# A change to a kernel

A Trainium2 kernel in raw Bass. Each change is traced through the code before it is run; then its result is given, and at the end why.

## The inputs

From the reference program:

~~~python
kernel_name = 'mk_cond_resid_d2_seqx_r2_5f345b'
_drawn_inputs = setup_inputs
def setup_inputs(seed: int=0):
    np.random.seed(seed)
    _w = jnp.asarray
    def _rec_inputs():
        import jax
        import jax.numpy as jnp
        _rk = jax.random.key(seed)
        x = -7.109e-05 + 0.9999 * jax.random.normal(jax.random.fold_in(_rk, 1), (128, 128, 1024), jnp.float32)
        _lenS = 128 - jax.random.randint(jax.random.fold_in(_rk, 7), (128,), 0, max(1, 128 // 4) + 1, jnp.int32)
        _lenS2 = 128 - jax.random.randint(jax.random.fold_in(_rk, 8), (128,), 0, max(1, 128 // 4) + 1, jnp.int32)
        itok_B_1_198 = jax.random.randint(jax.random.fold_in(_rk, 11), (128,), 1, 199, jnp.int32)
        itok_B_0_6 = jax.random.randint(jax.random.fold_in(_rk, 12), (128,), 0, 7, jnp.int32)
        return (x, itok_B_1_198, itok_B_0_6)
    x, itok_B_1_198, itok_B_0_6 = _rec_inputs()
    def _L0_cond_setup():
        import jax, jax.numpy as jnp
        import numpy as np
        B, C, T = (128, 128, 1024)
        S, D = (200, 128)
        key = jax.random.key(seed)
        k1, k2, k3 = jax.random.split(key, 3)
        x = jax.random.normal(k1, (B, C, T), dtype=jnp.float32)
        conditions = jax.random.randint(k2, (B,), 0, S, dtype=jnp.int64)
        weights = jax.random.normal(k3, (S, C, D), dtype=jnp.float32) / jnp.sqrt(jnp.float32(C))
        return {'x': x, 'conditions': conditions, 'weights': weights}
    _L0_cond_all = _L0_cond_setup()
    _L0_cond_in = {k: v for k, v in _L0_cond_all.items() if k in ('weights',)}
    del _L0_cond_all
    def _L1_cond_setup():
        import jax, jax.numpy as jnp
        import numpy as np
        B, T, D_IN, D_OUT = (16, 1024, 1024, 1024)
        N_ADAPTERS, RANK = (8, 16)
        key = jax.random.key(seed)
        k_x, k_w, k_a, k_b, k_s, k_idx = jax.random.split(key, 6)
        x = jax.random.normal(k_x, (B, T, D_IN), dtype=jnp.float32)
        W = jax.random.normal(k_w, (D_OUT, D_IN), dtype=jnp.float32) * (1.0 / np.sqrt(D_IN))
        A = jax.random.normal(k_a, (N_ADAPTERS, RANK, D_IN), dtype=jnp.float32) * 0.02
        Bm = jax.random.normal(k_b, (N_ADAPTERS, D_OUT, RANK), dtype=jnp.float32) * 0.02
        scalings = jnp.ones((N_ADAPTERS,), dtype=jnp.float32)
        adapter_idx = jax.random.randint(k_idx, (B,), 0, N_ADAPTERS, dtype=jnp.int32)
        return {'x': x, 'W': W, 'A': A, 'Bm': Bm, 'scalings': scalings, 'adapter_idx': adapter_idx}
    _L1_cond_all = _L1_cond_setup()
    _L1_cond_in = {k: v for k, v in _L1_cond_all.items() if k in ('W', 'A', 'Bm', 'scalings')}
    del _L1_cond_all
    return {'x': x, 'itok_B_1_198': itok_B_1_198, 'itok_B_0_6': itok_B_0_6, 'L0_cond_weights': _L0_cond_in['weights'], 'L1_cond_W': _L1_cond_in['W'], 'L1_cond_A': _L1_cond_in['A'], 'L1_cond_Bm': _L1_cond_in['Bm'], 'L1_cond_scalings': _L1_cond_in['scalings']}
def setup_inputs(seed=0):
    import zlib
    import numpy as np
    out = dict(_drawn_inputs(seed))
    spreads = {'L1_cond_scalings': (1.0, 0.2)}
    factors = {}
    for name, (base, spread) in spreads.items():
        noise = np.random.default_rng([zlib.crc32(name.encode()), seed]).standard_normal(out[name].shape)
        drawn = base * np.exp(spread * noise) if base else spread * noise
        out[name] = jnp.asarray(drawn.astype(out[name].dtype))
    for name, factor in factors.items():
        out[name] = (out[name] * factor).astype(out[name].dtype)
    return out
~~~

## The kernel

This version passes the check below.

~~~python
from contextlib import ExitStack
import concourse.bass as bass
from concourse import mybir
F32 = mybir.dt.float32
F32R = mybir.dt.float32r
I32 = mybir.dt.int32
ALU = mybir.AluOpType
AF = mybir.ActivationFunctionType
P = 128
HALF = 512
KH = 4
NPROD = 7
def bass_cond_then_lora(nc: bass.Bass, x_t, cond, adapter, cond_w, w_t, a_t, b_t, scalings, out):
    B, _, K, C = x_t.shape
    n_cond, _, D = cond_w.shape
    T, O = w_t.shape
    NA, _, _, R2 = a_t.shape
    R = R2 // 2
    NP = B // 2
    assert C == P and D == P and T == K * P and O == T and K == 2 * KH and O == 2 * HALF and NA * R == P
    assert B % 4 == 0 and R2 == 32
    CHUNKS = ((0, 0), (1, 1), (0, 1), (1, 0))
    Z11, Z22, Z12, Z21 = range(4)
    with ExitStack() as ctx:
        def sb(name, shape, dt):
            return ctx.enter_context(nc.sbuf_tensor(name, shape, dt))
        def psum(name):
            return ctx.enter_context(nc.psum_tensor(name, [P, 512], F32))
        def sem(name):
            return ctx.enter_context(nc.semaphore(name))
        w_parts = [sb(f"w_parts{s}", [P, 2, KH, HALF], F32R) for s in range(NPROD)]
        x_hi = [sb(f"x_hi{s}", [P, HALF], F32R) for s in range(NPROD)]
        x_lo = [sb(f"x_lo{s}", [P, HALF], F32R) for s in range(NPROD)]
        x_sum = [sb(f"x_sum{s}", [P, HALF], F32) for s in range(4)]
        x_raw0 = sb("x_raw0", [P, 2, K * C], F32)
        arena = sb("arena", [P, 9216], F32)
        m1 = sb("m1", [P, HALF], F32)
        m5 = sb("m5", [P, HALF], F32)
        u2 = sb("u2", [P, HALF], F32)
        z_parts = [sb(f"z_parts{s}", [P, 2, HALF], F32R) for s in range(2)]
        b_sel = [sb(f"b_sel{j}", [P, O], F32R) for j in range(2)]
        a_sel = [sb(f"a_sel{j}", [P, K, R2], F32) for j in range(2)]
        xa_t = [sb(f"xa_t{j}", [P, P], F32R) for j in range(2)]
        wc_raw = sb("wc_raw", [P, 2, D], F32)
        wc_hi = sb("wc_hi", [P, 2, D], F32R)
        wc_lo = sb("wc_lo", [P, 2, D], F32R)
        ident = sb("ident", [P, P], F32)
        scal = sb("scal", [P, 1], F32)
        cond_sb = sb("cond_sb", [1, B], I32)
        adapter_sb = sb("adapter_sb", [1, B], I32)
        b_scratch = nc.dram_tensor("b_scratch", (NA, R, 2, 3 * HALF), F32).ap()
        b_raw = arena[:, 0:1024]
        B11, B12, B22, B21 = (arena[:, 1024 + 2048 * q:1024 + 2048 * (q + 1)] for q in range(4))
        T1 = T2 = B11
        T3 = B12
        N4 = B21
        x_raw = (x_raw0[:, :, :], B22.rearrange("p (b t) -> p b t", b=2))
        out_sb = [arena[:, 512 * c:512 * (c + 1)] for c in range(4)]
        FIRST = (4, 5, 3, 6)
        RIGHT = (B11, T1, T2, B21, T3, B22, N4)
        def left(s, slot):
            lo, hi = x_raw[slot][:, 0, 0:HALF], x_raw[slot][:, 0, HALF:2 * HALF]
            return (lo, x_sum[0][:, :], x_sum[1][:, :], hi, x_sum[2][:, :], x_sum[3][:, :],
                    x_raw[slot][:, 1, HALF:2 * HALF])[s]
        def b_parts(c):
            if c == 2:
                return x_hi[2][:, :], x_lo[2][:, :]
            return z_parts[c][:, 0, :], z_parts[c][:, 1, :]
        a_ps = [psum(f"a_ps{s}") for s in range(2)]
        b_ps = psum("b_ps")
        d_ps = psum("d_ps")
        c_ps = psum("c_ps")
        xa_ps = psum("xa_ps")
        out_ps = [psum(f"out_ps{h}") for h in range(2)]
        BANK = (0, 1, 0, 2, 0, 1, 0)
        OPENS = (True, True, False, True, False, False, False)
        idx_loaded = sem("idx_loaded")
        x0_loaded = [sem(f"x0_loaded{s}") for s in range(4)]
        x_loaded = [sem(f"x_loaded{s}") for s in range(2)]
        wc_loaded = sem("wc_loaded")
        a_loaded = sem("a_loaded")
        b_sel_loaded = [sem(f"b_sel_loaded{j}") for j in range(2)]
        b11_loaded = [sem(f"b11_loaded{k}") for k in range(KH)]
        b21_loaded = [sem(f"b21_loaded{h}") for h in range(2)]
        b12_loaded = sem("b12_loaded")
        b22_loaded = sem("b22_loaded")
        b_loaded = sem("b_loaded")
        scal_loaded = sem("scal_loaded")
        b_saved = sem("b_saved")
        stored = [sem(f"stored{c}") for c in range(4)]
        zeros_set = sem("zeros_set")
        ident_ready = sem("ident_ready")
        eye_added = sem("eye_added")
        t_ready = sem("t_ready")
        w_hi_ready = sem("w_hi_ready")
        w_lo_ready = sem("w_lo_ready")
        b_diff = sem("b_diff")
        b_hi_ready = sem("b_hi_ready")
        b_lo_ready = sem("b_lo_ready")
        sum_ready = sem("sum_ready")
        x_hi_ready = sem("x_hi_ready")
        x_lo_ready = sem("x_lo_ready")
        x0_hi_ready = sem("x0_hi_ready")
        x0_lo_ready = sem("x0_lo_ready")
        first_done = sem("first_done")
        prod_done = sem("prod_done")
        xa_done = sem("xa_done")
        xa_hi_ready = sem("xa_hi_ready")
        xa_lo_ready = sem("xa_lo_ready")
        lr11_done = sem("lr11_done")
        lr12_done = sem("lr12_done")
        lr1_done = sem("lr1_done")
        m1_ready = sem("m1_ready")
        m5_ready = sem("m5_ready")
        u2_ready = sem("u2_ready")
        z_sum_ready = sem("z_sum_ready")
        z_hi_ready = sem("z_hi_ready")
        z_lo_ready = sem("z_lo_ready")
        wc_eye_added = sem("wc_eye_added")
        wc_hi_ready = sem("wc_hi_ready")
        wc_lo_ready = sem("wc_lo_ready")
        final_done = sem("final_done")
        out_act_ready = sem("out_act_ready")
        out_dve_ready = sem("out_dve_ready")
        block = ctx.enter_context(nc.Block())
        @block.sync
        def _(sp):
            def load_x(p, slot):
                sp.dma_start(x_raw[slot], x_t[bass.ds(2 * p, 2), :, :, :].rearrange("b p k c -> p b (k c)")
                             ).then_inc(x_loaded[slot], 16)
            def picks(p):
                conds, adapters = (
                    [sp.value_load(idx[0:1, bass.ds(2 * p + j, 1)], min_val=0, max_val=n - 1) for j in range(2)]
                    for idx, n in ((cond_sb, n_cond), (adapter_sb, NA)))
                return conds, adapters
            def load_wc(conds):
                for j in range(2):
                    sp.dma_start(wc_raw[:, j, :], cond_w[bass.ds(conds[j], 1), :, :].rearrange("s c d -> (s c) d")
                                 ).then_inc(wc_loaded, 16)
            def load_a(adapters):
                for j in range(2):
                    sp.dma_start(a_sel[j][:, :, :],
                                 a_t[bass.ds(adapters[j], 1), :, :, :].rearrange("a p k r -> (a p) k r")
                                 ).then_inc(a_loaded, 16)
            def load_b(adapters, j):
                rows = b_scratch[bass.ds(adapters[j], 1), :, :, j * HALF:j * HALF + O].rearrange("a r v o -> (a r v) o")
                for g in range(4):
                    sp.dma_start(b_sel[j][32 * g:32 * (g + 1), :].bitcast(F32), rows).then_inc(b_sel_loaded[j], 16)
            def held(value):
                return value if isinstance(value, int) else sp.snap(value)
            def store(row, c):
                h = CHUNKS[c][1]
                sp.dma_start(out[bass.ds(row, 1), :, h * HALF:(h + 1) * HALF].rearrange("b c t -> (b c) t"),
                             out_sb[c]).then_inc(stored[c], 16)
            def load_w(dst, k0, n, o0, landed):
                sp.dma_start(dst.rearrange("p (k o) -> p k o", k=n),
                             w_t[k0 * P:(k0 + n) * P, o0:o0 + HALF].rearrange("(k p) o -> p k o", p=P)
                             ).then_inc(landed, 16)
            def load_x0(s):
                j, h = s % 2, s // 2
                sp.dma_start(x_raw0[:, j, h * HALF:(h + 1) * HALF].rearrange("p (b k c) -> p b k c", b=1, k=KH),
                             x_t[j:j + 1, :, h * KH:(h + 1) * KH, :].rearrange("b p k c -> p b k c")
                             ).then_inc(x0_loaded[s], 16)
            load_x0(0)
            sp.dma_start(adapter_sb[:, :], adapter).then_inc(idx_loaded, 16)
            sp.dma_start(cond_sb[:, :], cond).then_inc(idx_loaded, 16)
            sp.dma_start(scal[:, :], scalings).then_inc(scal_loaded, 16)
            load_x0(1)
            load_x0(2)
            load_x0(3)
            sp.dma_start(b_raw, b_t).then_inc(b_loaded, 16)
            load_w(B21[:, 0:1024], KH, 2, 0, b21_loaded[0])
            load_w(B21[:, 1024:2048], KH + 2, 2, 0, b21_loaded[1])
            sp.wait_ge(idx_loaded, 32)
            conds, adapters = picks(0)
            load_a(adapters)
            load_w(B22, KH, KH, HALF, b22_loaded)
            load_w(B12, 0, KH, HALF, b12_loaded)
            load_wc(conds)
            sp.wait_ge(x0_lo_ready, 4)
            sp.wait_ge(xa_done, 1)
            load_x(1, 0)
            for c in range(3):
                for v, ready in enumerate((b_hi_ready, b_lo_ready)):
                    sp.wait_ge(ready, c + 1)
                    sp.dma_start(b_scratch[:, :, v, c * HALF:(c + 1) * HALF].rearrange("a r o -> (a r) o"),
                                 b_parts(c)[v].bitcast(F32)).then_inc(b_saved, 16)
            sp.wait_ge(b_saved, 96)
            load_b(adapters, 0)
            load_b(adapters, 1)
            def step(p, slot, loads_x=True, loads=True):
                if loads:
                    conds, adapters = picks(p + 1)
                row, before, before1 = held(2 * p), held(2 * p - 2), held(2 * p - 1)
                sp.wait_ge(out_act_ready, 2 * p)
                store(before1, Z22)
                if loads_x:
                    sp.wait_ge(x_lo_ready, 7 * p)
                    sp.wait_ge(xa_done, p + 1)
                    load_x(p + 2, slot)
                if loads:
                    if not loads_x:
                        sp.wait_ge(xa_done, p + 1)
                    load_a(adapters)
                sp.wait_ge(out_dve_ready, 2 * p)
                store(before, Z12)
                store(before1, Z21)
                if loads:
                    sp.wait_ge(wc_lo_ready, p + 1)
                    load_wc(conds)
                    sp.wait_ge(lr12_done, p + 1)
                    load_b(adapters, 0)
                    sp.wait_ge(lr1_done, p + 1)
                    load_b(adapters, 1)
                sp.wait_ge(out_act_ready, 2 * p + 1)
                store(row, Z11)
            conds, adapters = picks(1)
            load_a(adapters)
            sp.wait_ge(wc_lo_ready, 1)
            load_wc(conds)
            sp.wait_ge(lr12_done, 1)
            load_b(adapters, 0)
            sp.wait_ge(lr1_done, 1)
            load_b(adapters, 1)
            sp.wait_ge(out_act_ready, 1)
            store(0, Z11)
            sp.wait_ge(t_ready, 4)
            load_x(2, 1)
            step(1, 0)
            with sp.Fori(1, NP // 2 - 1) as i:
                step(2 * i, 1)
                step(2 * i + 1, 0)
            step(NP - 2, 1, loads_x=False)
            step(NP - 1, 0, loads_x=False, loads=False)
            sp.wait_ge(out_act_ready, 2 * NP)
            store(B - 1, Z22)
            sp.wait_ge(out_dve_ready, 2 * NP - 1)
            store(B - 2, Z12)
            sp.wait_ge(out_dve_ready, 2 * NP)
            store(B - 1, Z21)
            for c in range(4):
                sp.wait_ge(stored[c], 16 * NP)
        @block.tensor
        def _(pe):
            def product_step(s, slot, k):
                bank = (a_ps[slot], b_ps, c_ps)[BANK[s]]
                t = slice(k * C, (k + 1) * C)
                for lhs, v in ((x_hi, 0), (x_hi, 1), (x_lo, 0)):
                    mm = nc.tensor.matmul(bank[:, :], lhs[s][:, t], w_parts[s][:, v, k, :],
                                          start=OPENS[s] and k == 0 and v == 0 and lhs is x_hi,
                                          stop=k == KH - 1 and lhs is x_lo, skip_group_check=True)
                return mm
            def xa_product(p, slot):
                pe.wait_ge(a_loaded, 32 * (p + 1))
                for kk in range(KH):
                    for g in range(4):
                        j, k = g // 2, 2 * kk + g % 2
                        mm = nc.tensor.matmul(xa_ps[32 * g:32 * (g + 1), 0:C], a_sel[j][:, k, :],
                                              x_raw[slot][:, j, k * C:(k + 1) * C],
                                              start=kk == 0, stop=kk == KH - 1, skip_group_check=True)
                mm.then_inc(xa_done, 1)
            def low_rank(bank, j, half):
                return nc.tensor.matmul(bank[:, :], xa_t[j][:, :], b_sel[j][:, half * HALF:(half + 1) * HALF],
                                        start=False, stop=True, skip_group_check=True)
            def final(p, c):
                j = CHUNKS[c][0]
                pe.wait_ge(z_lo_ready, 4 * p + c + 1)
                zh, zl = z_parts[c % 2][:, 0, :], z_parts[c % 2][:, 1, :]
                o = out_ps[c % 2][:, :]
                nc.tensor.matmul(o, wc_hi[:, j, :], zh, start=True, stop=False)
                nc.tensor.matmul(o, wc_hi[:, j, :], zl, start=False, stop=False)
                nc.tensor.matmul(o, wc_lo[:, j, :], zh, start=False, stop=True).then_inc(final_done, 1)
            def first_product(bank, block, s, k, opens):
                t = slice(k * C, (k + 1) * C)
                for lhs, v in ((x_hi, 0), (x_hi, 1), (x_lo, 0)):
                    mm = nc.tensor.matmul(bank[:, :], lhs[FIRST[block]][:, t], w_parts[s][:, v, k, :],
                                          start=opens and k == 0 and v == 0 and lhs is x_hi, stop=False,
                                          skip_group_check=True)
                return mm
            def warm_up():
                pe.wait_ge(ident_ready, 1)
                for _ in range(10):
                    nc.tensor.matmul(xa_ps[:, 0:P], ident[:, :], ident[:, :], start=True, stop=True)
            def first_pair():
                for k in range(KH):
                    pe.wait_ge(w_lo_ready, k + 1)
                    if k == 0:
                        pe.wait_ge(x0_lo_ready, 1)
                    mm = first_product(a_ps[1], 0, 0, k, True)
                    if k == KH - 1:
                        mm.then_inc(first_done, 1)
                    if k == 0:
                        pe.wait_ge(x0_lo_ready, 2)
                    mm = first_product(a_ps[0], 1, 0, k, True)
                mm.then_inc(first_done, 1)
                for s in range(4):
                    pe.wait_ge(x0_loaded[s], 16)
                xa_product(0, 0)
                pe.wait_ge(x0_lo_ready, 4)
                for k in range(KH):
                    if k % 2 == 0:
                        pe.wait_ge(w_lo_ready, 5 + k // 2)
                    first_product(c_ps, 2, 3, k, True)
                    if k == 0:
                        pe.wait_ge(m5_ready, 1)
                    first_product(a_ps[0], 3, 3, k, False)
                for k in range(KH):
                    if k % 2 == 0:
                        pe.wait_ge(w_lo_ready, 7 + k // 2)
                    mm = first_product(b_ps, 2, 5, k, True)
                    if k == KH - 1:
                        mm.then_inc(first_done, 1)
                    mm = first_product(d_ps, 3, 5, k, True)
                mm.then_inc(first_done, 1)
                for bank, block in ((d_ps, 1), (b_ps, 0)):
                    for k in range(KH):
                        if k % 2 == 0:
                            pe.wait_ge(w_lo_ready, 9 + k // 2)
                        mm = first_product(bank, block, 1, k, False)
                    mm.then_inc(first_done, 1)
                pe.wait_ge(xa_lo_ready, 2)
                pe.wait_ge(b_sel_loaded[0], 64)
                low_rank(c_ps, 0, 0).then_inc(lr11_done, 1)
                pe.wait_ge(b_sel_loaded[1], 64)
                low_rank(d_ps, 1, 0)
                low_rank(a_ps[0], 1, 0)
                low_rank(a_ps[0], 1, 1).then_inc(lr1_done, 1)
                low_rank(b_ps, 0, 1).then_inc(lr12_done, 1)
            def step(p, slot, nth, second=False):
                def product(s, mid=None):
                    pe.wait_ge(x_lo_ready, 7 * p + s - 6)
                    if second:
                        pe.wait_ge(w_lo_ready, {2: 11, 4: 12, 6: 13}.get(s, 10))
                    for k in range(KH):
                        mm = product_step(s, 1 - slot, k)
                        if k == KH - 1:
                            mm.then_inc(prod_done, 1)
                        if k == 1 and mid is not None:
                            mid()
                a_bank = a_ps[1 - slot]
                def final_z12():
                    pe.wait_ge(out_act_ready, 2 * p - 1)
                    final(p - 1, Z12)
                def final_z21():
                    pe.wait_ge(out_act_ready, 2 * p)
                    final(p - 1, Z21)
                def final_z11():
                    pe.wait_ge(wc_lo_ready, p + 1)
                    pe.wait_ge(out_dve_ready, 2 * p - 1)
                    final(p, Z11)
                def final_z22():
                    pe.wait_ge(out_dve_ready, 2 * p)
                    final(p, Z22)
                if not second:
                    pe.wait_ge(z_lo_ready, 4 * p - 4)
                product(0, None if second else final_z12)
                pe.wait_ge(xa_lo_ready, 2 * p)
                pe.wait_ge(x_loaded[slot], 16 * (nth + 1))
                xa_product(p, slot)
                if second:
                    pe.wait_ge(wc_lo_ready, 1)
                    final(0, Z11)
                    final(0, Z22)
                pe.wait_ge(z_sum_ready, 3 * p)
                product(1, final_z12 if second else final_z21)
                pe.wait_ge(m1_ready, p + 1)
                product(2, final_z21 if second else None)
                product(3)
                pe.wait_ge(xa_lo_ready, 2 * p + 2)
                pe.wait_ge(b_sel_loaded[0], 64 * (p + 1))
                low_rank(c_ps, 0, 0).then_inc(lr11_done, 1)
                pe.wait_ge(u2_ready, p + 1)
                pe.wait_ge(b_sel_loaded[1], 64 * (p + 1))
                low_rank(a_bank, 1, 0)
                product(4)
                pe.wait_ge(m5_ready, p + 1)
                product(5, final_z11)
                low_rank(b_ps, 0, 1).then_inc(lr12_done, 1)
                pe.wait_ge(z_sum_ready, 3 * p + 2)
                low_rank(a_bank, 1, 1).then_inc(lr1_done, 1)
                product(6, final_z22)
            warm_up()
            first_pair()
            step(1, 0, 0, second=True)
            with pe.Fori(1, NP // 2) as i:
                step(2 * i, 1, i - 1)
                step(2 * i + 1, 0, i)
            pe.wait_ge(out_act_ready, 2 * NP - 1)
            final(NP - 1, Z12)
            pe.wait_ge(out_act_ready, 2 * NP)
            final(NP - 1, Z21)
        @block.scalar
        def _(act):
            def w_high(s, cols=slice(0, 2048)):
                nc.scalar.copy(w_parts[s][:, 0, :, :].rearrange("p k o -> p (k o)")[:, cols], RIGHT[s][:, cols]
                               ).then_inc(w_hi_ready, 1)
            def x0_high(block):
                j, h = block % 2, block // 2
                act.wait_ge(x0_loaded[block], 16)
                nc.scalar.copy(x_hi[FIRST[block]][:, :], x_raw0[:, j, h * HALF:(h + 1) * HALF]
                               ).then_inc(x0_hi_ready, 1)
            def b_high(c):
                src = x_sum[0][:, :] if c == 2 else b_raw[:, c * HALF:(c + 1) * HALF]
                nc.scalar.activation(b_parts(c)[0], src, AF.Copy, scale=scal[:, 0:1]).then_inc(b_hi_ready, 1)
            def x_high(s, p, slot, nth, second=False):
                if not second:
                    act.wait_ge(prod_done, 7 * p + s - 13)
                if s in (0, 3, 6):
                    act.wait_ge(x_loaded[slot], 16 * (nth + 1))
                else:
                    act.wait_ge(sum_ready, 4 * p + {1: -3, 2: -2, 4: -1, 5: 0}[s])
                nc.scalar.copy(x_hi[s][:, :], left(s, slot)).then_inc(x_hi_ready, 1)
            def z_high(p, c, bank, first=False):
                if c == Z21 and first:
                    act.wait_ge(lr1_done, 1)
                elif c == Z21:
                    act.wait_ge(prod_done, 7 * p)
                else:
                    act.wait_ge(z_sum_ready, 3 * p + c + 1)
                if first and c in (Z11, Z22):
                    act.wait_ge(b_saved, 96)
                else:
                    act.wait_ge(final_done, 4 * p + c - 1)
                src = (m1, m5, u2, bank)[c]
                nc.scalar.copy(z_parts[c % 2][:, 0, :], src[:, :]).then_inc(z_hi_ready, 1)
            def out_copy(p, c, first=False):
                act.wait_ge(final_done, 4 * p + c + 1)
                if not first:
                    act.wait_ge(stored[c], 16 * p)
                else:
                    act.wait_ge(b_lo_ready, 3)
                nc.scalar.copy(out_sb[c], out_ps[c % 2][:, :]).then_inc(out_act_ready, 1)
            def take_m1(p, bank):
                act.wait_ge(prod_done, 7 * p - 6)
                nc.scalar.copy(m1[:, :], bank[:, :]).then_inc(m1_ready, 1)
            def take_m5(p):
                act.wait_ge(prod_done, 7 * p - 5)
                nc.scalar.copy(m5[:, :], b_ps[:, :]).then_inc(m5_ready, 1)
            def take_u2(p, bank):
                act.wait_ge(prod_done, 7 * p - 4)
                nc.scalar.copy(u2[:, :], bank[:, :]).then_inc(u2_ready, 1)
            def xa_high(p):
                act.wait_ge(xa_done, p + 1)
                nc.scalar.copy(xa_t[0][0:64, :], xa_ps[0:64, 0:C]).then_inc(xa_hi_ready, 1)
                nc.scalar.copy(xa_t[1][64:128, :], xa_ps[64:128, 0:C]).then_inc(xa_hi_ready, 1)
            def wc_high(p, first=False):
                act.wait_ge(wc_eye_added, p + 1)
                if not first:
                    act.wait_ge(final_done, 4 * p)
                nc.scalar.copy(wc_hi[:, :, :], wc_raw[:, :, :]).then_inc(wc_hi_ready, 1)
            def load_b11(k):
                act.dma_start(B11[:, HALF * k:HALF * (k + 1)], w_t[k * P:(k + 1) * P, 0:HALF]
                              ).then_inc(b11_loaded[k], 16)
            load_b11(0)
            load_b11(1)
            act.wait_ge(ident_ready, 1)
            nc.scalar.copy(m1[:, 0:P], ident[:, :])
            load_b11(2)
            load_b11(3)
            x0_high(0)
            act.wait_ge(eye_added, 1)
            w_high(0, slice(0, 512))
            x0_high(1)
            for k in range(1, KH):
                act.wait_ge(eye_added, k + 1)
                w_high(0, slice(512 * k, 512 * (k + 1)))
            x0_high(2)
            x0_high(3)
            for h in range(2):
                act.wait_ge(b21_loaded[h], 16)
                w_high(3, slice(1024 * h, 1024 * (h + 1)))
            act.wait_ge(first_done, 2)
            nc.scalar.copy(m5[:, :], a_ps[0][:, :]).then_inc(m5_ready, 1)
            xa_high(0)
            act.wait_ge(b_loaded, 16)
            act.wait_ge(scal_loaded, 16)
            b_high(0)
            b_high(1)
            act.wait_ge(b_diff, 1)
            b_high(2)
            nc.scalar.copy(m1[:, :], a_ps[1][:, :]).then_inc(m1_ready, 1)
            for h in range(2):
                act.wait_ge(eye_added, 6 + 2 * h)
                w_high(5, slice(1024 * h, 1024 * (h + 1)))
            nc.scalar.copy(u2[:, :], a_ps[1][:, :]).then_inc(u2_ready, 1)
            for h in range(2):
                act.wait_ge(t_ready, h + 1)
                w_high(1, slice(1024 * h, 1024 * (h + 1)))
            wc_high(0, first=True)
            x_high(0, 1, 0, 0, second=True)
            x_high(1, 1, 0, 0, second=True)
            act.wait_ge(t_ready, 3)
            w_high(2)
            act.wait_ge(b_saved, 96)
            x_high(2, 1, 0, 0, second=True)
            z_high(0, Z11, None, first=True)
            z_high(0, Z22, None, first=True)
            act.wait_ge(z_lo_ready, 1)
            take_m1(1, a_ps[1])
            act.wait_ge(first_done, 3)
            x_high(3, 1, 0, 0, second=True)
            xa_high(1)
            z_high(0, Z12, None, first=True)
            out_copy(0, Z11, first=True)
            z_high(0, Z21, a_ps[0], first=True)
            out_copy(0, Z22, first=True)
            act.wait_ge(t_ready, 4)
            w_high(4)
            take_m5(1)
            act.wait_ge(first_done, 6)
            x_high(4, 1, 0, 0, second=True)
            x_high(5, 1, 0, 0, second=True)
            wc_high(1)
            take_u2(1, a_ps[1])
            act.wait_ge(t_ready, 5)
            w_high(6)
            z_high(1, Z11, a_ps[1])
            x_high(6, 1, 0, 0, second=True)
            x_high(0, 2, 1, 0)
            x_high(1, 2, 1, 0)
            z_high(1, Z22, a_ps[1])
            x_high(2, 2, 1, 0)
            x_high(3, 2, 1, 0)
            z_high(1, Z12, a_ps[1])
            out_copy(1, Z11)
            x_high(4, 2, 1, 0)
            x_high(5, 2, 1, 0)
            def step(p, slot, nth, next_nth, last=False):
                bank = a_ps[1 - slot]
                z_high(p - 1, Z21, a_ps[slot])
                out_copy(p - 1, Z22)
                x_high(6, p, slot, nth)
                take_m1(p, bank)
                if not last:
                    x_high(0, p + 1, 1 - slot, next_nth)
                xa_high(p)
                take_m5(p)
                wc_high(p)
                if not last:
                    x_high(1, p + 1, 1 - slot, next_nth)
                take_u2(p, bank)
                if not last:
                    x_high(2, p + 1, 1 - slot, next_nth)
                z_high(p, Z11, bank)
                if not last:
                    x_high(3, p + 1, 1 - slot, next_nth)
                z_high(p, Z22, bank)
                if not last:
                    x_high(4, p + 1, 1 - slot, next_nth)
                z_high(p, Z12, bank)
                out_copy(p, Z11)
                if not last:
                    x_high(5, p + 1, 1 - slot, next_nth)
            with act.Fori(1, NP // 2 - 1) as i:
                step(2 * i, 1, i - 1, i)
                step(2 * i + 1, 0, i, i)
            step(NP - 2, 1, NP // 2 - 2, NP // 2 - 1)
            step(NP - 1, 0, NP // 2 - 1, None, last=True)
            z_high(NP - 1, Z21, a_ps[1])
            out_copy(NP - 1, Z22)
        @block.vector
        def _(dve):
            def w_low(s, nth, cols=slice(0, 2048)):
                dve.wait_ge(w_hi_ready, nth)
                nc.vector.tensor_tensor(w_parts[s][:, 1, :, :].rearrange("p k o -> p (k o)")[:, cols],
                                        RIGHT[s][:, cols],
                                        w_parts[s][:, 0, :, :].rearrange("p k o -> p (k o)")[:, cols].bitcast(F32),
                                        ALU.subtract).then_inc(w_lo_ready, 1)
            def right_sum(dst, first, second):
                nc.vector.tensor_tensor(dst, first, second, ALU.subtract).then_inc(t_ready, 1)
            def x0_low(block):
                j, h = block % 2, block // 2
                dve.wait_ge(x0_hi_ready, block + 1)
                nc.vector.tensor_tensor(x_lo[FIRST[block]][:, :], x_raw0[:, j, h * HALF:(h + 1) * HALF],
                                        x_hi[FIRST[block]][:, :].bitcast(F32), ALU.subtract).then_inc(x0_lo_ready, 1)
            def b_low(c):
                src = x_sum[0][:, :] if c == 2 else b_raw[:, c * HALF:(c + 1) * HALF]
                dve.wait_ge(b_hi_ready, c + 1)
                hi, lo = b_parts(c)
                nc.vector.scalar_tensor_tensor(lo, src, scal[:, 0:1], hi.bitcast(F32), ALU.mult, ALU.subtract
                                               ).then_inc(b_lo_ready, 1)
            def x_low(s, p, slot):
                dve.wait_ge(x_hi_ready, 7 * p + s - 6)
                nc.vector.tensor_tensor(x_lo[s][:, :], left(s, slot), x_hi[s][:, :].bitcast(F32), ALU.subtract
                                        ).then_inc(x_lo_ready, 1)
            def z_sum(p, c, bank, first=False):
                if c == Z11:
                    dve.wait_ge(lr11_done, p + 1)
                    dve.wait_ge(m1_ready, p + 1)
                elif c == Z22:
                    if first:
                        dve.wait_ge(lr1_done, 1)
                    else:
                        dve.wait_ge(prod_done, 7 * p - 2)
                    dve.wait_ge(m5_ready, p + 1)
                else:
                    dve.wait_ge(lr12_done, p + 1)
                    dve.wait_ge(u2_ready, p + 1)
                acc, held = ((c_ps, m1), (bank, m5), (b_ps, u2))[c]
                nc.vector.tensor_tensor(held[:, :], acc[:, :], held[:, :], ALU.add).then_inc(z_sum_ready, 1)
            def z_low(p, c, bank):
                dve.wait_ge(z_hi_ready, 4 * p + c + 1)
                if c != Z21:
                    dve.wait_ge(z_sum_ready, 3 * p + c + 1)
                src = (m1, m5, u2, bank)[c]
                nc.vector.tensor_tensor(z_parts[c % 2][:, 1, :], src[:, :], z_parts[c % 2][:, 0, :].bitcast(F32),
                                        ALU.subtract).then_inc(z_lo_ready, 1)
            def xa_low(p):
                for j, (here, there) in enumerate(((slice(0, 64), slice(64, 128)), (slice(64, 128), slice(0, 64)))):
                    dve.wait_ge(xa_hi_ready, 2 * p + j + 1)
                    nc.vector.tensor_tensor(xa_t[j][there, :], xa_ps[here, 0:C], xa_t[j][here, :].bitcast(F32),
                                            ALU.subtract).then_inc(xa_lo_ready, 1)
            def out_copy(p, c, first=False):
                dve.wait_ge(final_done, 4 * p + c + 1)
                if not first:
                    dve.wait_ge(stored[c], 16 * p)
                else:
                    dve.wait_ge(t_ready, 5)
                nc.vector.tensor_copy(out_sb[c], out_ps[c % 2][:, :]).then_inc(out_dve_ready, 1)
            x0_low(0)
            w_low(0, 1, slice(0, 512))
            x0_low(1)
            for k in range(1, KH):
                w_low(0, k + 1, slice(512 * k, 512 * (k + 1)))
            x0_low(2)
            x0_low(3)
            w_low(3, 5, slice(0, 1024))
            w_low(3, 6, slice(1024, 2048))
            xa_low(0)
            for c in range(3):
                b_low(c)
            w_low(5, 7, slice(0, 1024))
            w_low(5, 8, slice(1024, 2048))
            dve.wait_ge(b12_loaded, 16)
            for h in range(2):
                cols = slice(1024 * h, 1024 * (h + 1))
                right_sum(T1[:, cols], B12[:, cols], B11[:, cols])
            for h in range(2):
                w_low(1, 9 + h, slice(1024 * h, 1024 * (h + 1)))
            dve.wait_ge(t_ready, 2)
            dve.wait_ge(w_lo_ready, 10)
            right_sum(T2, B22, T1)
            x_low(0, 1, 0)
            x_low(1, 1, 0)
            w_low(2, 11)
            z_sum(0, Z11, None, first=True)
            z_sum(0, Z22, d_ps, first=True)
            z_low(0, Z11, None)
            z_low(0, Z22, None)
            z_sum(0, Z12, None, first=True)
            x_low(2, 1, 0)
            z_low(0, Z12, None)
            xa_low(1)
            right_sum(T3, B22, B12)
            z_low(0, Z21, a_ps[0])
            x_low(3, 1, 0)
            w_low(4, 12)
            x_low(4, 1, 0)
            dve.wait_ge(t_ready, 3)
            right_sum(N4, B21, T2)
            out_copy(0, Z12, first=True)
            x_low(5, 1, 0)
            z_sum(1, Z11, a_ps[1])
            out_copy(0, Z21, first=True)
            z_low(1, Z11, a_ps[1])
            w_low(6, 13)
            x_low(6, 1, 0)
            z_sum(1, Z22, a_ps[1])
            x_low(0, 2, 1)
            z_low(1, Z22, a_ps[1])
            x_low(1, 2, 1)
            x_low(2, 2, 1)
            z_sum(1, Z12, a_ps[1])
            x_low(3, 2, 1)
            z_low(1, Z12, a_ps[1])
            x_low(4, 2, 1)
            def step(p, slot, last=False):
                bank = a_ps[1 - slot]
                x_low(5, p, slot)
                z_low(p - 1, Z21, a_ps[slot])
                x_low(6, p, slot)
                out_copy(p - 1, Z12)
                if not last:
                    x_low(0, p + 1, 1 - slot)
                xa_low(p)
                out_copy(p - 1, Z21)
                if not last:
                    x_low(1, p + 1, 1 - slot)
                z_sum(p, Z11, bank)
                if not last:
                    x_low(2, p + 1, 1 - slot)
                z_low(p, Z11, bank)
                z_sum(p, Z22, bank)
                if not last:
                    x_low(3, p + 1, 1 - slot)
                z_low(p, Z22, bank)
                z_sum(p, Z12, bank)
                if not last:
                    x_low(4, p + 1, 1 - slot)
                z_low(p, Z12, bank)
            with dve.Fori(1, NP // 2 - 1) as i:
                step(2 * i, 1)
                step(2 * i + 1, 0)
            step(NP - 2, 1)
            step(NP - 1, 0, last=True)
            z_low(NP - 1, Z21, a_ps[1])
            out_copy(NP - 1, Z12)
            out_copy(NP - 1, Z21)
        @block.gpsimd
        def _(pool):
            def add_eye(quarter, k):
                eye = quarter[:, k * HALF + k * P:k * HALF + (k + 1) * P]
                nc.gpsimd.tensor_tensor(eye, eye, ident[:, :], ALU.add).then_inc(eye_added, 1)
            def left_sums(p, slot, nth, second=False):
                a11, a12 = x_raw[slot][:, 0, 0:HALF], x_raw[slot][:, 0, HALF:2 * HALF]
                a21, a22 = x_raw[slot][:, 1, 0:HALF], x_raw[slot][:, 1, HALF:2 * HALF]
                s1, s2, s3, s4 = (t[:, :] for t in x_sum)
                pool.wait_ge(x_loaded[slot], 16 * (nth + 1))
                if not second:
                    pool.wait_ge(x_lo_ready, 7 * p - 12)
                nc.gpsimd.tensor_tensor(s1, a21, a22, ALU.add).then_inc(sum_ready, 1)
                pool.wait_ge(sum_ready, 4 * p - 3)
                if not second:
                    pool.wait_ge(x_lo_ready, 7 * p - 11)
                nc.gpsimd.tensor_tensor(s2, s1, a11, ALU.subtract).then_inc(sum_ready, 1)
                if not second:
                    pool.wait_ge(x_lo_ready, 7 * p - 9)
                nc.gpsimd.tensor_tensor(s3, a11, a21, ALU.subtract).then_inc(sum_ready, 1)
                pool.wait_ge(sum_ready, 4 * p - 2)
                if not second:
                    pool.wait_ge(x_lo_ready, 7 * p - 8)
                nc.gpsimd.tensor_tensor(s4, a12, s2, ALU.subtract).then_inc(sum_ready, 1)
            def wc_eye(p):
                pool.wait_ge(wc_loaded, 32 * (p + 1))
                for j in range(2):
                    op = nc.gpsimd.tensor_tensor(wc_raw[:, j, :], wc_raw[:, j, :], ident[:, :], ALU.add)
                op.then_inc(wc_eye_added, 1)
            def wc_low(p):
                pool.wait_ge(wc_hi_ready, p + 1)
                nc.gpsimd.tensor_tensor(wc_lo[:, :, :], wc_raw[:, :, :], wc_hi[:, :, :].bitcast(F32), ALU.subtract
                                        ).then_inc(wc_lo_ready, 1)
            nc.gpsimd.memset(ident[:, :], 0.0).then_inc(zeros_set, 1)
            pool.wait_ge(zeros_set, 1)
            nc.gpsimd.affine_select(out=ident[:, :], in_=ident[:, :], compare_op=ALU.not_equal, fill=1.0, base=0,
                                    pattern=[[-1, P]], channel_multiplier=1).then_inc(ident_ready, 1)
            pool.wait_ge(ident_ready, 1)
            for k in range(KH):
                pool.wait_ge(b11_loaded[k], 16)
                add_eye(B11, k)
            pool.wait_ge(b_loaded, 16)
            nc.gpsimd.tensor_tensor(x_sum[0][:, :], b_raw[:, 0:HALF], b_raw[:, HALF:2 * HALF], ALU.subtract
                                    ).then_inc(b_diff, 1)
            pool.wait_ge(b22_loaded, 16)
            for k in range(KH):
                add_eye(B22, k)
            wc_eye(0)
            wc_low(0)
            pool.wait_ge(b_lo_ready, 3)
            left_sums(1, 0, 0, second=True)
            wc_eye(1)
            left_sums(2, 1, 0)
            wc_low(1)
            wc_eye(2)
            def step(p, slot, next_nth):
                left_sums(p + 1, 1 - slot, next_nth)
                wc_low(p)
                wc_eye(p + 1)
            with pool.Fori(1, NP // 2 - 1) as i:
                step(2 * i, 1, i)
                step(2 * i + 1, 0, i)
            step(NP - 2, 1, NP // 2 - 1)
            wc_low(NP - 1)
_INS = ["x_t", "cond", "adapter", "cond_w", "w_t", "a_t", "b_t", "scalings"]
def kernel(x, itok_B_1_198, itok_B_0_6, L0_cond_weights, L1_cond_W, L1_cond_A, L1_cond_Bm, L1_cond_scalings):
    import numpy as np
    from concourse import bacc
    from concourse.bass_utils import run_bass_kernel_spmd
    n_batches, C, T = x.shape
    n_adapters, rank, d_in = L1_cond_A.shape
    a_t = np.asarray(L1_cond_A).reshape(n_adapters, rank, d_in // P, P).transpose(0, 3, 2, 1)
    laid_out = {
        "x_t": np.asarray(x).reshape(n_batches, C, T // P, P).transpose(0, 3, 2, 1),
        "cond": np.asarray(itok_B_1_198).reshape(1, -1),
        "adapter": np.asarray(itok_B_0_6).reshape(1, -1),
        "cond_w": np.asarray(L0_cond_weights),
        "w_t": np.asarray(L1_cond_W).T,
        "a_t": np.repeat(a_t, 2, axis=3),
        "b_t": np.asarray(L1_cond_Bm).transpose(0, 2, 1).reshape(n_adapters * rank, -1),
        "scalings": np.repeat(np.asarray(L1_cond_scalings), rank).reshape(-1, 1),
    }
    nc = bacc.Bacc("TRN2", target_bir_lowering=False, num_devices=1, dynamic_dma_scratch_size=256)
    arrays, aps = {}, []
    for name in _INS:
        a = np.ascontiguousarray(laid_out[name])
        arrays[name + "_dram"] = a
        aps.append(nc.dram_tensor(name + "_dram", a.shape, mybir.dt.from_np(a.dtype), kind="ExternalInput").ap())
    out = nc.dram_tensor("out_dram", x.shape, F32, kind="ExternalOutput").ap()
    bass_cond_then_lora(nc, *aps, out)
    return run_bass_kernel_spmd(nc, [arrays], core_ids=[0]).results[0]["out_dram"]
~~~

## The check

Each version is built for the chip and then run in the instruction-level simulator with its race detector on. The run must end, and the outputs must be finite and agree with the reference within bounds. A version can fail by a data race, a semaphore race, a deadlock, NaN or inf, wrong values, a read of memory that it has not written, or a refusal by the build. The simulator fills memory that was never written with NaN and refuses most reads of bytes that still belong to an earlier tile.

## Change 1, to the kernel above

~~~diff
--- before.py
+++ after.py
@@ -39,7 +39,7 @@
         u2 = sb("u2", [P, HALF], F32)
         z_parts = [sb(f"z_parts{s}", [P, 2, HALF], F32R) for s in range(2)]
         b_sel = [sb(f"b_sel{j}", [P, O], F32R) for j in range(2)]
-        a_sel = [sb(f"a_sel{j}", [P, K, R2], F32) for j in range(2)]
+        a_sel = [[sb(f"a_sel{s}{j}", [P, K, R2], F32) for j in range(2)] for s in range(2)]
         xa_t = [sb(f"xa_t{j}", [P, P], F32R) for j in range(2)]
         wc_raw = sb("wc_raw", [P, 2, D], F32)
         wc_hi = sb("wc_hi", [P, 2, D], F32R)
@@ -128,18 +128,17 @@
             def load_x(p, slot):
                 sp.dma_start(x_raw[slot], x_t[bass.ds(2 * p, 2), :, :, :].rearrange("b p k c -> p b (k c)")
                              ).then_inc(x_loaded[slot], 16)
+            def pick(idx, n, p):
+                return [sp.value_load(idx[0:1, bass.ds(2 * p + j, 1)], min_val=0, max_val=n - 1) for j in range(2)]
             def picks(p):
-                conds, adapters = (
-                    [sp.value_load(idx[0:1, bass.ds(2 * p + j, 1)], min_val=0, max_val=n - 1) for j in range(2)]
-                    for idx, n in ((cond_sb, n_cond), (adapter_sb, NA)))
-                return conds, adapters
+                return pick(cond_sb, n_cond, p), pick(adapter_sb, NA, p)
             def load_wc(conds):
                 for j in range(2):
                     sp.dma_start(wc_raw[:, j, :], cond_w[bass.ds(conds[j], 1), :, :].rearrange("s c d -> (s c) d")
                                  ).then_inc(wc_loaded, 16)
-            def load_a(adapters):
+            def load_a(adapters, s):
                 for j in range(2):
-                    sp.dma_start(a_sel[j][:, :, :],
+                    sp.dma_start(a_sel[s][j][:, :, :],
                                  a_t[bass.ds(adapters[j], 1), :, :, :].rearrange("a p k r -> (a p) k r")
                                  ).then_inc(a_loaded, 16)
             def load_b(adapters, j):
@@ -173,7 +172,7 @@
             load_w(B21[:, 1024:2048], KH + 2, 2, 0, b21_loaded[1])
             sp.wait_ge(idx_loaded, 32)
             conds, adapters = picks(0)
-            load_a(adapters)
+            load_a(adapters, 0)
             load_w(B22, KH, KH, HALF, b22_loaded)
             load_w(B12, 0, KH, HALF, b12_loaded)
             load_wc(conds)
@@ -189,8 +188,11 @@
             load_b(adapters, 0)
             load_b(adapters, 1)
             def step(p, slot, loads_x=True, loads=True):
+                loads_a = loads and slot == 0
                 if loads:
                     conds, adapters = picks(p + 1)
+                if loads_a:
+                    adapters2 = pick(adapter_sb, NA, p + 2)
                 row, before, before1 = held(2 * p), held(2 * p - 2), held(2 * p - 1)
                 sp.wait_ge(out_act_ready, 2 * p)
                 store(before1, Z22)
@@ -198,10 +200,9 @@
                     sp.wait_ge(x_lo_ready, 7 * p)
                     sp.wait_ge(xa_done, p + 1)
                     load_x(p + 2, slot)
-                if loads:
-                    if not loads_x:
-                        sp.wait_ge(xa_done, p + 1)
-                    load_a(adapters)
+                if loads_a:
+                    load_a(adapters, 0)
+                    load_a(adapters2, 1)
                 sp.wait_ge(out_dve_ready, 2 * p)
                 store(before, Z12)
                 store(before1, Z21)
@@ -215,7 +216,7 @@
                 sp.wait_ge(out_act_ready, 2 * p + 1)
                 store(row, Z11)
             conds, adapters = picks(1)
-            load_a(adapters)
+            load_a(adapters, 1)
             sp.wait_ge(wc_lo_ready, 1)
             load_wc(conds)
             sp.wait_ge(lr12_done, 1)
@@ -250,12 +251,11 @@
                                           start=OPENS[s] and k == 0 and v == 0 and lhs is x_hi,
                                           stop=k == KH - 1 and lhs is x_lo, skip_group_check=True)
                 return mm
-            def xa_product(p, slot):
-                pe.wait_ge(a_loaded, 32 * (p + 1))
+            def xa_product(s, slot):
                 for kk in range(KH):
                     for g in range(4):
                         j, k = g // 2, 2 * kk + g % 2
-                        mm = nc.tensor.matmul(xa_ps[32 * g:32 * (g + 1), 0:C], a_sel[j][:, k, :],
+                        mm = nc.tensor.matmul(xa_ps[32 * g:32 * (g + 1), s * C:(s + 1) * C], a_sel[s][j][:, k, :],
                                               x_raw[slot][:, j, k * C:(k + 1) * C],
                                               start=kk == 0, stop=kk == KH - 1, skip_group_check=True)
                 mm.then_inc(xa_done, 1)
@@ -295,6 +295,7 @@
                 mm.then_inc(first_done, 1)
                 for s in range(4):
                     pe.wait_ge(x0_loaded[s], 16)
+                pe.wait_ge(a_loaded, 32)
                 xa_product(0, 0)
                 pe.wait_ge(x0_lo_ready, 4)
                 for k in range(KH):
@@ -354,9 +355,17 @@
                 if not second:
                     pe.wait_ge(z_lo_ready, 4 * p - 4)
                 product(0, None if second else final_z12)
-                pe.wait_ge(xa_lo_ready, 2 * p)
-                pe.wait_ge(x_loaded[slot], 16 * (nth + 1))
-                xa_product(p, slot)
+                if slot == 1:
+                    pe.wait_ge(xa_lo_ready, 2 * p)
+                    pe.wait_ge(a_loaded, 32 * (p + 2))
+                    pe.wait_ge(x_loaded[1], 16 * (nth + 1))
+                    xa_product(0, 1)
+                    pe.wait_ge(x_loaded[0], 16 * (nth + 2))
+                    xa_product(1, 0)
+                elif second:
+                    pe.wait_ge(a_loaded, 64)
+                    pe.wait_ge(x_loaded[0], 16)
+                    xa_product(1, 0)
                 if second:
                     pe.wait_ge(wc_lo_ready, 1)
                     final(0, Z11)
@@ -439,10 +448,13 @@
             def take_u2(p, bank):
                 act.wait_ge(prod_done, 7 * p - 4)
                 nc.scalar.copy(u2[:, :], bank[:, :]).then_inc(u2_ready, 1)
-            def xa_high(p):
+            def xa_high(p, odd, first=False):
                 act.wait_ge(xa_done, p + 1)
-                nc.scalar.copy(xa_t[0][0:64, :], xa_ps[0:64, 0:C]).then_inc(xa_hi_ready, 1)
-                nc.scalar.copy(xa_t[1][64:128, :], xa_ps[64:128, 0:C]).then_inc(xa_hi_ready, 1)
+                if not first:
+                    act.wait_ge(lr1_done, p)
+                here = slice(odd * C, (odd + 1) * C)
+                nc.scalar.copy(xa_t[0][0:64, :], xa_ps[0:64, here]).then_inc(xa_hi_ready, 1)
+                nc.scalar.copy(xa_t[1][64:128, :], xa_ps[64:128, here]).then_inc(xa_hi_ready, 1)
             def wc_high(p, first=False):
                 act.wait_ge(wc_eye_added, p + 1)
                 if not first:
@@ -471,7 +483,7 @@
                 w_high(3, slice(1024 * h, 1024 * (h + 1)))
             act.wait_ge(first_done, 2)
             nc.scalar.copy(m5[:, :], a_ps[0][:, :]).then_inc(m5_ready, 1)
-            xa_high(0)
+            xa_high(0, 0, first=True)
             act.wait_ge(b_loaded, 16)
             act.wait_ge(scal_loaded, 16)
             b_high(0)
@@ -499,7 +511,7 @@
             take_m1(1, a_ps[1])
             act.wait_ge(first_done, 3)
             x_high(3, 1, 0, 0, second=True)
-            xa_high(1)
+            xa_high(1, 1)
             z_high(0, Z12, None, first=True)
             out_copy(0, Z11, first=True)
             z_high(0, Z21, a_ps[0], first=True)
@@ -533,7 +545,7 @@
                 take_m1(p, bank)
                 if not last:
                     x_high(0, p + 1, 1 - slot, next_nth)
-                xa_high(p)
+                xa_high(p, 1 - slot)
                 take_m5(p)
                 wc_high(p)
                 if not last:
@@ -605,10 +617,11 @@
                 src = (m1, m5, u2, bank)[c]
                 nc.vector.tensor_tensor(z_parts[c % 2][:, 1, :], src[:, :], z_parts[c % 2][:, 0, :].bitcast(F32),
                                         ALU.subtract).then_inc(z_lo_ready, 1)
-            def xa_low(p):
+            def xa_low(p, odd):
                 for j, (here, there) in enumerate(((slice(0, 64), slice(64, 128)), (slice(64, 128), slice(0, 64)))):
                     dve.wait_ge(xa_hi_ready, 2 * p + j + 1)
-                    nc.vector.tensor_tensor(xa_t[j][there, :], xa_ps[here, 0:C], xa_t[j][here, :].bitcast(F32),
+                    nc.vector.tensor_tensor(xa_t[j][there, :], xa_ps[here, odd * C:(odd + 1) * C],
+                                            xa_t[j][here, :].bitcast(F32),
                                             ALU.subtract).then_inc(xa_lo_ready, 1)
             def out_copy(p, c, first=False):
                 dve.wait_ge(final_done, 4 * p + c + 1)
@@ -626,7 +639,7 @@
             x0_low(3)
             w_low(3, 5, slice(0, 1024))
             w_low(3, 6, slice(1024, 2048))
-            xa_low(0)
+            xa_low(0, 0)
             for c in range(3):
                 b_low(c)
             w_low(5, 7, slice(0, 1024))
@@ -650,7 +663,7 @@
             z_sum(0, Z12, None, first=True)
             x_low(2, 1, 0)
             z_low(0, Z12, None)
-            xa_low(1)
+            xa_low(1, 1)
             right_sum(T3, B22, B12)
             z_low(0, Z21, a_ps[0])
             x_low(3, 1, 0)
@@ -682,7 +695,7 @@
                 out_copy(p - 1, Z12)
                 if not last:
                     x_low(0, p + 1, 1 - slot)
-                xa_low(p)
+                xa_low(p, 1 - slot)
                 out_copy(p - 1, Z21)
                 if not last:
                     x_low(1, p + 1, 1 - slot)
~~~

### Trace

1. The hunks in order.
 - `a_sel` becomes two sets of two tiles.
 - `pick` splits the index reads, and `load_a` takes a set `s`.
 - The prologue loads set 0 for pair 0 and set 1 for pair 1.
 - SP `step` loads A only when `slot == 0`, for pairs p+1 and p+2. The `not loads_x` wait on `xa_done` goes.
 - `xa_product(s, slot)` writes `xa_ps` columns s*128 to (s+1)*128. Its wait on `a_loaded` moves to the callers.
 - PE `step` does two xa products at even p and none at odd p, except p=1.
 - `xa_high` gains a column half and a `lr1_done` wait. `xa_low` gains a column half.

2. Does SBUF still fit? Bytes per partition:
 - w_parts 114688, x_hi and x_lo 28672, x_sum 8192, x_raw0 8192, arena 36864: 196608.
 - m1, m5, u2 6144; z_parts 8192; b_sel 8192: 219136.
 - a_sel, now 4 × 1024: 223232.
 - xa_t 1024, three wc tiles 3072, ident 512: 227840.
 - scal 4, the two index rows 1024: 228868.
 The Trainium skill's SBUF page gives 224 KiB active, 229376. The kernel asks for 256 bytes of DMA scratch, leaving at most 229120. The margin is at most 252 bytes; rounding `scal` up to 32 or 64 bytes keeps it inside.

3. Do the A counts agree? Prologue: 32 after pair 0, 64 after pair 1. SP `step(1, 0)` adds 64, for pairs 2 and 3: 128. PE at p=2 waits `32 * (p + 2)` = 128. SP step 3 brings 192, and PE at p=4 waits 192. Last trip, i=30: SP step 61 loads pairs 62 and 63, reaching 32*64 = 2048; PE at p=62 waits 2048. `adapters2` there reads indices 126 and 127, inside B=128. Step 62 has slot 1 and step 63 has `loads=False`, so neither loads A. The counts agree.

4. Could A be overwritten early, or the semaphore be filled by a later load? Step p=1 issues its loads after `sp.wait_ge(xa_done, p + 1)` = 2, when both earlier products are done. Step 3 waits for 4, after pairs 2 and 3. PE waits for the full total before it makes the increments that release the next loads, so no later DMA can fill a pending count. The removed wait served step 62, which now loads no A.

5. The x slots. PE p=2 has nth=0: `x_loaded[1]` >= 16 is pair 2, and `x_loaded[0]` >= 32 is pair 3. At p=32, nth=15: 256 and 272, for pairs 32 and 33. At p=62, nth=30: 496 and 512, for pairs 62 and 63. Slot 0 has 32 odd pairs, hence 512. `load_x(4, 1)` waits `xa_done` 3, after pair 2's product. `load_x(5, 0)` waits 4, after pair 3's. Each refill follows its reader.

6. Does the earlier need for pair p+1 close a cycle? At p=2, PE needs `load_x(3, 0)`. SP issues it in step 1 after `out_act_ready` 2, `x_lo_ready` 7 and `xa_done` 2. The first comes from pair 0's Z22 output. The second comes from `x_low(6, 1)`, whose `x_high(6, 1, ..., second=True)` has no product wait. At a middle p=32, SP step 31 needs `x_lo_ready` 217, which rests on `prod_done` 7*31-7 = 210, the last product of PE step 30. None of it waits on PE step 32. A's loads follow with no further wait. No cycle appears.

7. `xa_t` reuse. `xa_done` 4 is now reached in PE step 2, a step before `xa_high(3)` needs it. The new `act.wait_ge(lr1_done, p)` waits for 3, made in PE step 2 by `low_rank(a_bank, 1, 1)`, after the other three low-rank matmuls. In `first_pair` the `b_ps` low-rank matmul follows the `lr1_done` one, but `xa_high(1, 1)` also waits `xa_done` 2, later still on PE. The Trainium skill's TensorE page has matmuls complete in program order, so this is ordered.

8. Do accumulation flags damage the first half? The skill's PSUM page says `first_mm` clears only bits over the bank × quadrant, not data. Set 0's group is complete before set 1's `start=kk == 0` matmuls begin. Values in columns 0:128 remain. Each g writes exactly one 32-partition quadrant. Both halves fit 256 of the bank's 512 columns.

9. Who reads `xa_ps` while PE writes it? At p=2 PE runs `xa_product(0, 1)`, whose last matmul raises `xa_done` to 3. It then waits only `x_loaded[0]` >= 32, which the early SP load may already have met, and runs 16 more matmuls into `xa_ps` columns 128:256 on all four quadrants. ACT in `step(2, 1, ...)` is past `take_m1(2, ...)` (`prod_done` 8) and `x_high(0, 3, ...)` (also 8). `xa_high(2, 0)` waits `xa_done` 3 and `lr1_done` 2, the latter made in PE step 1. So ACT is released the moment the first product ends, and reads `xa_ps[0:64, 0:128]`, then `[64:128, 0:128]`. DVE's `xa_low(2, 0)` follows on `xa_hi_ready`. Nothing makes these reads wait for `xa_done` 4, and nothing makes PE wait for `xa_lo_ready` 6 before its second product.

10. Do disjoint columns excuse it? The PSUM page says a TensorE write and a ScalarE or VectorE read collide in one bank × quadrant even at disjoint columns, and that guards must be by bank × quadrant. Partitions 0:64 are quadrants 0 and 1, which g=0 and g=1 write. So it is a bank conflict. Before the change, each pair's single product waited `xa_lo_ready` 2p, so every earlier read had ended.

11. Do the other `xa_ps` uses hold? At p=1, `xa_product(1, 0)` comes after PE's wait for `xa_lo_ready` 2 in `first_pair`, so pair 0's reads are done. The odd pair's reads in step 3 precede PE step 4's write through `xa_lo_ready` 8. ACT on partitions 64:128 beside DVE on 0:64 is different quadrants. Only the even pair's read is open, in every even step from 2 to 62.

12. Weighing: space, counts, x and A buffers, `xa_t` and accumulation bits hold. The unordered access is ACT's and DVE's read of `xa_ps[:, 0:128]` against PE's write of the same bank's second half, first at pair 2. It is likely to coincide in time, since ACT is released exactly as PE starts the second product. Should only overlapping bytes be judged, the values would be right. The forecast is a PSUM bank conflict.

Verdict before the run: it fails with a data race (chance of passing: 24 in 100).

### Result

The version failed with a data race.

~~~text
PsumBankConflict: PSUM bank conflict (core 0): Activation READ(xa_ps) and the earlier PE WRITE(xa_ps) both use PSUM bank 5, partitions 0-31, and nothing orders them: the earlier instruction is PE instruction #293 and engine Activation is only synchronized with PE instructions through #280.
Prior Instruction I-1151 :  PE Matmult out=[dt.float32@xa_ps_set+128:[[512, 32], [1, 128]]] in=[dt.float32@x_raw0_set+768:[[2048, 128], [1, 128]], dt.float32@a_sel10_set+192:[[256, 128], [1, 32]]] start_tensor_calc=False stop_tensor_calc=True tile_size=(128, 32) tile_position=(0, 0) 
Current Instruction I-1649 : ACT TensorCopy wait:S[lr1_done]>=R[Activation_tmp_1603] out=[dt.float32r@xa_t0_set:[[128, 64], [1, 128]]] in=[dt.float32@xa_ps_set:[[512, 64], [1, 128]]]  update:S[xa_hi_ready]++1
~~~

## Trying a fix

Step 9 found this. ACT I-1649 is the `xa_ps[0:64, 0:128]` copy, synchronized only through PE #280; PE I-1151, #293, writes columns from 128 in bank 5, partitions 0-31. `xa_high` at even p must wait for both products, `xa_done` p+2; `xa_low` inherits that through `xa_hi_ready`.

~~~diff
--- before.py
+++ after.py
@@ -450,5 +450,5 @@
                 nc.scalar.copy(u2[:, :], bank[:, :]).then_inc(u2_ready, 1)
             def xa_high(p, odd, first=False):
-                act.wait_ge(xa_done, p + 1)
+                act.wait_ge(xa_done, p + 1 if first else p + (2 - odd))
                 if not first:
                     act.wait_ge(lr1_done, p)
~~~

Pair 0 waits 1, pair 1 waits 2, pairs 2 and 3 both wait 4, and pair 62 waits 64. PE's next write waits `xa_lo_ready`, after both pairs' reads. ACT's preceding `x_high(0, 3, ...)` already needs the odd pair's load, so no new cycle is expected. The remaining risk is a fault hidden behind the first, or the first half being read after the second half's start cleared its bits. The paired products and buffers stay unchanged. Chance of passing: 86 in 100.

The patched version passed the check.

The run confirms that holding ACT's even-pair read until both products have ended clears the conflict without a deadlock; the patched version was not run on a chip. The patch cures the fault. It gives up reading the even pair's half during the second product, an overlap that one bank forbids. Another place is `d_ps`, which no printed line uses after `z_sum(0, Z22, d_ps, first=True)`: set 1 could go there, with a wait for that read.

## Why change 1 failed

The Trainium skill's PSUM page decides it: a TensorE write and a ScalarE or VectorE read in one bank × quadrant collide, even at disjoint columns. Before the change, `xa_done` p+1 marked the only product of pair p, and the next one waited `xa_lo_ready`, so no write could follow the release of a reader before its reads had ended. On a chip, accesses that overlap in time raise `PSUM_COLLISION` and the reads mostly return wrong data (not run).

The trace in hindsight. The forecast was right, and steps 9 and 10 decided it; both hold. Recounted: 228868 bytes against at most 229120 leaves at most 252; A loads reach 2048; `x_loaded[0]` reaches 512; `x_lo_ready` 217 rests on `prod_done` 210. The result settles step 12's doubt about disjoint columns: the checker counts them as a conflict. The build reached simulation, so step 2's finding that the space suffices holds. The patched version keeps the halved bank, the A sets and the earlier x need, which bears out steps 3 to 8 in the simulator only.

To carry over. When two matmul groups are put in different columns of one PSUM bank, check in every bank × quadrant they share that a reader of the first is ordered against the second group's writes: either the reader waits for a semaphore count that is reached only after those writes, or the second group waits until the reader has finished.
